# A change to a kernel

A Trainium2 kernel in Tile. Each change is traced through the code before it is run; then its result is given, and at the end why.

## The inputs

The reference program's inputs, by name, type and shape:

~~~text
L0_attn_x: float32 [8, 512, 512]
L0_attn_W_in: float32 [2048, 512]
L0_attn_conv_w: float32 [1024, 1, 4]
L0_attn_conv_b: float32 [1024]
L0_attn_W_x: float32 [33, 1024]
L0_attn_A_log: float32 [1024, 16]
L0_attn_dt_bias: float32 [1024]
L0_attn_out_W: float32 [512, 1024]
L0_attn_D: float32 [1024]
L0_ffn_ln1_w: float32 [512]
L0_ffn_ln2_w: float32 [512]
L0_ffn_Wq: float32 [512, 512]
L0_ffn_Wk: float32 [512, 512]
L0_ffn_Wv: float32 [512, 512]
L0_ffn_Wo: float32 [512, 512]
L0_ffn_A: float32 [512, 16]
L0_ffn_B: float32 [16, 2048]
L0_ffn_W_in_base: float32 [2048, 512]
L0_ffn_W_up_base: float32 [2048, 512]
L0_ffn_W_down: float32 [512, 2048]
~~~

## The kernel

This version passes the check below.

~~~python
import math
from contextlib import ExitStack
import concourse.bass as bass
import concourse.tile as tile
from concourse import mybir
from concourse._compat import with_exitstack
from concourse.bass import ts
from concourse.masks import make_identity
F32 = mybir.dt.float32
AF = mybir.ActivationFunctionType
ALU = mybir.AluOpType
AX = mybir.AxisListType
PSUM = bass.MemoryType.PSUM
DRAM = bass.MemoryType.DRAM
P = 128
NB = 8
S = 512
DM = 512
KT = DM // P
TT = S // P
DI = 1024
ND = DI // P
NS = 16
NH = 16
HD = DM // NH
HG = NH * HD // P
NF = 2048 // P
R = 16
LN_EPS = 1e-5
RMS_EPS = 1e-6
MOD_SCALE = 0.1
MASKED = -1e30
QD = 32
@with_exitstack
def mamba_gated_ffn_kernel(
    ctx: ExitStack,
    tc: tile.TileContext,
    x: bass.AP,
    w_in: bass.AP,
    conv_w: bass.AP,
    conv_b: bass.AP,
    w_x: bass.AP,
    a_log: bass.AP,
    dt_bias: bass.AP,
    out_w: bass.AP,
    d_skip: bass.AP,
    ln1_w: bass.AP,
    ln2_w: bass.AP,
    w_q: bass.AP,
    w_k: bass.AP,
    w_v: bass.AP,
    w_o: bass.AP,
    lora_a: bass.AP,
    lora_b: bass.AP,
    w_ffn: bass.AP,
    out: bass.AP,
):
    nc = tc.nc
    const = ctx.enter_context(tc.tile_pool(name="const", bufs=1))
    dram = ctx.enter_context(tc.tile_pool(name="scratch", bufs=1, space=DRAM))
    scr_x = [dram.tile([P, 2 * KT, S], F32, tag=f"scr_x{b}", name=f"scr_x{b}") for b in range(NB)]
    scr_m = [dram.tile([R, S], F32, tag=f"scr_m{b}", name=f"scr_m{b}") for b in range(NB)]
    scr_p = [dram.tile([2 * NS + 1, S], F32, tag=f"scr_p{b}", name=f"scr_p{b}") for b in range(NB)]
    scr_c = [dram.tile([DI, S], F32, tag=f"scr_c{b}", name=f"scr_c{b}") for b in range(NB)]
    scr_a = dram.tile([NS, DI], F32, tag="scr_a", name="scr_a")
    ident = const.tile([P, P], F32, tag="ident", name="ident")
    make_identity(nc, ident)
    stats = const.tile([P, NB, TT, 2], F32, tag="stats", name="stats")
    with ExitStack() as c1:
        wp = c1.enter_context(tc.tile_pool(name="a_w", bufs=1))
        row = c1.enter_context(tc.tile_pool(name="a_row", bufs=8))
        big = c1.enter_context(tc.tile_pool(name="a_big", bufs=2))
        sm = c1.enter_context(tc.tile_pool(name="a_small", bufs=4))
        pp = c1.enter_context(tc.tile_pool(name="a_p", bufs=8))
        ps_s = c1.enter_context(tc.tile_pool(name="a_ps_s", bufs=2, space=PSUM))
        ps_mm = c1.enter_context(tc.tile_pool(name="a_ps_mm", bufs=2, space=PSUM))
        ps_o = c1.enter_context(tc.tile_pool(name="a_ps_o", bufs=1, space=PSUM))
        xts = {}
        def load_x(b):
            xts[b] = []
            for tt in range(TT):
                xt = row.tile([P, DM], F32, tag="xt", name=f"xt_{b}_{tt}")
                nc.sync.dma_start(xt, x[b, ts(tt, P), :])
                xts[b].append(xt)
        load_x(0)
        ln1 = wp.tile([P, KT], F32, tag="ln1", name="ln1")
        nc.gpsimd.dma_start(ln1, ln1_w)
        ln2 = wp.tile([P, KT], F32, tag="ln2", name="ln2")
        nc.gpsimd.dma_start(ln2, ln2_w)
        a_sb = wp.tile([P, KT, R], F32, tag="a_sb", name="a_sb")
        nc.gpsimd.dma_start(a_sb, lora_a)
        wq = wp.tile([P, HG, KT, P], F32, tag="wq", name="wq")
        wk = wp.tile([P, HG, KT, P], F32, tag="wk", name="wk")
        wv = wp.tile([P, KT, DM], F32, tag="wv", name="wv")
        wo = wp.tile([P, KT, DM], F32, tag="wo", name="wo")
        nc.sync.dma_start(wv, w_v)
        nc.sync.dma_start(wq, w_q)
        nc.sync.dma_start(wk, w_k)
        nc.sync.dma_start(wo, w_o)
        eps_ln = wp.tile([P, 1], F32, tag="eps_ln", name="eps_ln")
        nc.vector.memset(eps_ln, LN_EPS)
        eps_rms = wp.tile([P, 1], F32, tag="eps_rms", name="eps_rms")
        nc.vector.memset(eps_rms, RMS_EPS)
        mask = wp.tile([P, P], F32, tag="mask", name="mask")
        nc.gpsimd.memset(mask, 0.0)
        nc.gpsimd.affine_select(
            out=mask, in_=mask, pattern=[[-1, P]], compare_op=ALU.is_ge,
            fill=MASKED, base=0, channel_multiplier=1,
        )
        woa = wp.tile([P, HG, R], F32, tag="woa", name="woa")
        for hg in range(HG):
            ps = ps_mm.tile([P, 512], F32, tag="mm", name=f"ps_woa_{hg}")
            for jt in range(KT):
                nc.tensor.matmul(
                    ps[:, :R], lhsT=wo[:, jt, ts(hg, P)], rhs=a_sb[:, jt, :],
                    start=(jt == 0), stop=(jt == KT - 1),
                )
            nc.vector.tensor_copy(woa[:, hg, :], ps[:, :R])
        scale = 1.0 / math.sqrt(HD)
        xhT, x1 = {}, {}
        norm, vals, qks, mods, outs = {}, {}, {}, {}, {}
        def normalise(b):
            xt = xts.pop(b)
            mv = sm.tile([P, TT, 2], F32, tag="mv", name=f"mv_{b}")
            for tt in range(TT):
                st = sm.tile([P, nc.vector.BN_STATS_DIM], F32, tag="bn", name=f"bn_{b}_{tt}")
                nc.vector.bn_stats(out=st, in_=xt[tt])
                nc.vector.bn_aggr(out=mv[:, tt, :], in_=st)
            sd = sm.tile([P, TT], F32, tag="sd", name=f"sd_{b}")
            nc.scalar.activation(sd, mv[:, :, 1], AF.Sqrt, bias=eps_ln)
            nc.vector.tensor_copy(stats[:, b, :, 0], mv[:, :, 0])
            nc.vector.reciprocal(stats[:, b, :, 1], sd)
            rstd = stats[:, b, :, 1]
            v2 = sm.tile([P, TT], F32, tag="v2", name=f"v2_{b}")
            nc.vector.tensor_tensor(v2, mv[:, :, 1], rstd, ALU.mult)
            nc.vector.tensor_tensor(v2, v2, rstd, ALU.mult)
            sd2 = sm.tile([P, TT], F32, tag="sd2", name=f"sd2_{b}")
            nc.scalar.activation(sd2, v2, AF.Sqrt, bias=eps_rms)
            rs2 = sm.tile([P, TT], F32, tag="rs2", name=f"rs2_{b}")
            nc.vector.reciprocal(rs2, sd2)
            norm[b] = []
            for tt in range(TT):
                n = row.tile([P, DM], F32, tag="xn", name=f"xn_{b}_{tt}", bufs=5)
                nc.vector.tensor_scalar(
                    n, xt[tt], stats[:, b, tt, 0:1], stats[:, b, tt, 1:2],
                    ALU.subtract, ALU.mult,
                )
                h = row.tile([P, DM], F32, tag="xh", name=f"xh_{b}_{tt}", bufs=5)
                nc.scalar.activation(h, n, AF.Copy, scale=rs2[:, tt : tt + 1])
                norm[b].append((n, h))
            xhT[b] = big.tile([P, 2 * KT, S], F32, tag="xnhT", name=f"xnhT_{b}")
            x1[b] = big.tile([P, KT, S], F32, tag="x1T", name=f"x1T_{b}")
            vals[b] = big.tile([P, TT, DM], F32, tag="v_sb", name=f"v_{b}")
        def turn(b, kt):
            ps = ps_mm.tile([P, 512], F32, tag="mm", name=f"ps_xn_{b}_{kt}")
            for tt in range(TT):
                nc.tensor.transpose(ps[:, ts(tt, P)], norm[b][tt][0][:, ts(kt, P)], ident)
            nc.vector.tensor_copy(xhT[b][:, kt, :], ps)
            ps = ps_mm.tile([P, 512], F32, tag="mm", name=f"ps_xh_{b}_{kt}")
            for tt in range(TT):
                nc.tensor.transpose(ps[:, ts(tt, P)], norm[b][tt][1][:, ts(kt, P)], ident)
            nc.scalar.activation(x1[b][:, kt, :], ps, AF.Copy, scale=ln1[:, kt : kt + 1])
            nc.vector.tensor_scalar(
                xhT[b][:, KT + kt, :], ps, ln2[:, kt : kt + 1], None, ALU.mult
            )
            if kt == KT - 1:
                nc.gpsimd.dma_start(scr_x[b], xhT[b])
        def values(b, tt):
            ps = ps_mm.tile([P, 512], F32, tag="mm", name=f"ps_v_{b}_{tt}")
            for kt in range(KT):
                nc.tensor.matmul(
                    ps, lhsT=x1[b][:, kt, ts(tt, P)], rhs=wv[:, kt, :],
                    start=(kt == 0), stop=(kt == KT - 1),
                )
            nc.scalar.copy(vals[b][:, tt, :], ps)
        def query_key(b, hg, w, nm):
            ps = ps_mm.tile([P, 512], F32, tag="mm", name=f"ps_{nm}_{b}_{hg}")
            for kt in range(KT):
                nc.tensor.matmul(
                    ps, lhsT=w[:, hg, kt, :], rhs=x1[b][:, kt, :],
                    start=(kt == 0), stop=(kt == KT - 1),
                )
            t = pp.tile([P, S], F32, tag=nm, name=f"{nm}_{b}_{hg}", bufs=2)
            if nm == "q":
                nc.scalar.copy(t, ps)
            else:
                nc.vector.tensor_copy(t, ps)
            qks[b, hg, nm] = t
        def probabilities(b, hg, qt, i):
            qT, kT = qks[b, hg, "q"], qks[b, hg, "k"]
            w = (qt + 1) * P
            at = f"{b}_{hg}_{qt}_{i}"
            sc = ps_s.tile([P, 2, 512], F32, tag="s", name=f"s_{at}")
            for n in range(2):
                h = 2 * i + n
                nc.tensor.matmul(
                    sc[:, n, :w], lhsT=qT[ts(h, HD), ts(qt, P)], rhs=kT[ts(h, HD), :w],
                    start=True, stop=True,
                )
            nc.vector.tensor_tensor(
                sc[:, :, qt * P : w], sc[:, :, qt * P : w],
                mask.unsqueeze(1).to_broadcast([P, 2, P]), ALU.add,
            )
            mx = sm.tile([P, 2], F32, tag="mx", name=f"mx_{at}")
            nc.vector.reduce_max(mx, sc[:, :, :w], axis=AX.X)
            nc.vector.tensor_scalar(mx, mx, -scale, None, ALU.mult)
            den = sm.tile([P, 2], F32, tag="den", name=f"den_{at}")
            pr = pp.tile([P, 2, S], F32, tag="p", name=f"p_{at}", bufs=4)
            for n in range(2):
                nc.scalar.activation(
                    pr[:, n, :w], sc[:, n, :w], AF.Exp, bias=mx[:, n : n + 1],
                    scale=scale, accum_out=den[:, n : n + 1],
                )
            nc.vector.reciprocal(den, den)
            for n in range(2):
                nc.vector.tensor_scalar(
                    pr[:, n, :w], pr[:, n, :w], den[:, n : n + 1], None, ALU.mult
                )
            return pr
        def attend(b, hg, qt, i, pr):
            w = (qt + 1) * P
            at = f"{b}_{hg}_{qt}_{i}"
            if (b, hg) not in outs:
                outs[b, hg] = ps_o.tile([P, S], F32, tag="o", name=f"o_ps_{b}_{hg}")
            o_ps = outs[b, hg]
            pts = []
            for n in range(2):
                ps = ps_mm.tile([P, 512], F32, tag="mm", name=f"ps_pt_{at}_{n}")
                for kt in range(qt + 1):
                    nc.tensor.transpose(ps[:, ts(kt, P)], pr[:, n, ts(kt, P)], ident)
                pt = pp.tile([P, S], F32, tag="pt", name=f"pt_{at}_{n}", bufs=6)
                if n == 0:
                    nc.scalar.copy(pt[:, :w], ps[:, :w])
                else:
                    nc.vector.tensor_copy(pt[:, :w], ps[:, :w])
                pts.append(pt)
            for kt in range(qt + 1):
                for n in range(2):
                    h = 2 * i + n
                    nc.tensor.matmul(
                        o_ps[ts(h, HD), ts(qt, P)],
                        lhsT=vals[b][:, kt, hg * P + h * HD : hg * P + (h + 1) * HD],
                        rhs=pts[n][:, ts(kt, P)],
                        start=(kt == 0), stop=(kt == qt),
                    )
            if (qt, i) != (TT - 1, 1):
                return
            if hg == 0:
                mods[b] = ps_o.tile([R, S], F32, tag="mod", name=f"mod_ps_{b}")
            o_sb = pp.tile([P, S], F32, tag="o_sb", name=f"o_{b}_{hg}", bufs=2)
            nc.scalar.copy(o_sb, o_ps)
            nc.tensor.matmul(
                mods[b], lhsT=woa[:, hg, :], rhs=o_sb, start=(hg == 0), stop=(hg == HG - 1)
            )
            if hg == HG - 1:
                modulation(b)
        def modulation(b):
            ha = ps_mm.tile([P, 512], F32, tag="mm", name=f"ps_ha_{b}")
            for kt in range(KT):
                nc.tensor.matmul(
                    ha[:R, :], lhsT=a_sb[:, kt, :], rhs=xhT[b][:, KT + kt, :],
                    start=(kt == 0), stop=(kt == KT - 1),
                )
            th = pp.tile([R, S], F32, tag="mod_t", name=f"mod_t_{b}", bufs=2)
            nc.scalar.activation(th, mods[b], AF.Tanh)
            nc.vector.scalar_tensor_tensor(th, th, MOD_SCALE, ha[:R, :], ALU.mult, ALU.mult)
            nc.gpsimd.dma_start(scr_m[b], th)
        def prepare(b):
            return (
                [lambda: normalise(b)]
                + [lambda kt=kt: turn(b, kt) for kt in range(KT)]
                + [lambda tt=tt: values(b, tt) for tt in range(TT)]
            )
        def project(b, hg):
            query_key(b, hg, wq, "q")
            query_key(b, hg, wk, "k")
        for part in prepare(0):
            part()
        project(0, 0)
        last = None
        for b in range(NB):
            if b + 1 < NB:
                load_x(b + 1)
                parts = prepare(b + 1)
            else:
                parts = []
            for hg in range(HG):
                for qt in range(TT):
                    for i in range(2):
                        pr = probabilities(b, hg, qt, i)
                        if last is not None:
                            attend(*last)
                        last = (b, hg, qt, i, pr)
                        if hg > 0 and parts:
                            parts.pop(0)()
                        if (qt, i) == (2, 0):
                            if hg + 1 < HG:
                                project(b, hg + 1)
                            elif b + 1 < NB:
                                project(b + 1, 0)
        attend(*last)
    wp = ctx.enter_context(tc.tile_pool(name="w", bufs=1))
    wst = ctx.enter_context(tc.tile_pool(name="wst", bufs=2))
    act = ctx.enter_context(tc.tile_pool(name="act", bufs=2))
    xcp = ctx.enter_context(tc.tile_pool(name="xcp", bufs=2 * ND))
    mp = ctx.enter_context(tc.tile_pool(name="mp", bufs=NF))
    scan = ctx.enter_context(tc.tile_pool(name="scan", bufs=9))
    tmp = ctx.enter_context(tc.tile_pool(name="tmp", bufs=2))
    ps_mm = ctx.enter_context(tc.tile_pool(name="ps_mm", bufs=4, space=PSUM))
    ps_y = ctx.enter_context(tc.tile_pool(name="ps_y", bufs=1, space=PSUM))
    ps_a = ctx.enter_context(tc.tile_pool(name="ps_a", bufs=1, space=PSUM))
    def const_tile(shape, name, src):
        t = wp.tile(shape, F32, tag=name, name=name)
        nc.sync.dma_start(t, src)
        return t
    xnt, ht = {}, {}
    def load_xn(b):
        xnt[b] = act.tile([P, KT, S], F32, tag="xnt", name=f"xnt_{b}")
        nc.sync.dma_start(xnt[b], scr_x[b][:, :KT, :])
    def load_h(b):
        ht[b] = act.tile([P, KT, S], F32, tag="ht", name=f"ht_{b}", bufs=1)
        nc.sync.dma_start(ht[b], scr_x[b][:, KT:, :])
        modh[b] = act.tile([2 * QD, S], F32, tag="modh", name=f"modh_{b}", bufs=1)
        for i in range(2):
            nc.sync.dma_start(modh[b][i * QD : i * QD + R, :], scr_m[b])
    xc, gates, mlp, modh, spread, ys = {}, {}, {}, {}, {}, {}
    load_xn(0)
    cw = const_tile([P, ND, 4], "cw", conv_w)
    cb = const_tile([P, ND], "cb", conv_b)
    dsk = const_tile([P, ND], "dsk", d_skip)
    al = scan.tile([P, ND, NS], F32, tag="x", name="al")
    nc.sync.dma_start(al, a_log)
    alt = scan.tile([NS, ND, P], F32, tag="x", name="alt")
    for h in range(2):
        ps = ps_mm.tile([P, 512], F32, tag="mm", name=f"ps_al_{h}")
        for d in range(4):
            nc.tensor.transpose(ps[:NS, ts(d, P)], al[:, 4 * h + d, :], ident)
        nc.vector.tensor_copy(
            alt[:, 4 * h : 4 * h + 4, :], ps[:NS, :].rearrange("n (d p) -> n d p", d=4)
        )
    nc.sync.dma_start(scr_a, alt.rearrange("n d p -> n (d p)"))
    an = wp.tile([P, ND * 4, 4], F32, tag="an", name="an")
    for n in range(NS):
        nc.sync.dma_start(
            an[n * 8 : n * 8 + 8], scr_a[n].rearrange("(g c i) -> c g i", c=8, i=4)
        )
    dtb = const_tile([P, ND], "dtb", dt_bias)
    wx = const_tile([P, ND, 2 * NS + 1], "wx", w_x)
    lob = wp.tile([2 * QD, NF // 2, P], F32, tag="lob", name="lob")
    for i in range(2):
        nc.sync.dma_start(
            lob[i * QD : i * QD + R], lora_b.rearrange("r (f i c) -> i r f c", i=2, c=P)[i]
        )
    nc.vector.tensor_scalar(cw, cw, 0.5, None, ALU.mult)
    nc.vector.tensor_scalar(cb, cb, 0.5, None, ALU.mult)
    nc.scalar.activation(an, an, AF.Exp)
    nc.vector.tensor_scalar(an, an, -1.0, None, ALU.mult)
    ones = wp.tile([P, P], F32, tag="ones", name="ones")
    nc.vector.memset(ones, 1.0)
    dts = wp.tile([P, 1], F32, tag="dts", name="dts")
    nc.vector.reduce_sum(dts, dtb, axis=AX.X)
    ps = ps_mm.tile([P, 512], F32, tag="mm", name="ps_dtb")
    nc.tensor.matmul(ps[:, 0:1], lhsT=ones, rhs=dts, start=True, stop=True)
    mb = wp.tile([P, 1], F32, tag="mb", name="mb")
    nc.vector.tensor_scalar(mb, ps[:, 0:1], 1.0 / DI, None, ALU.mult)
    sel = wp.tile([P, 4, QD], F32, tag="sel", name="sel")
    for i in range(4):
        w = scan.tile([P, NS, QD], F32, tag="x", name=f"sel_{i}")
        nc.gpsimd.memset(w, 0.0)
        nc.gpsimd.affine_select(
            out=w, in_=w, pattern=[[-QD, NS], [-1, QD]], compare_op=ALU.not_equal,
            fill=1.0, base=i, channel_multiplier=4,
        )
        nc.vector.reduce_sum(sel[:, i, :], w.rearrange("p n m -> p m n"), axis=AX.X)
    decay = ps_a.tile([P, 2, S], F32, tag="decay", name="decay")
    nc.vector.memset(decay[:, :, 0:1], 0.0)
    dtb_ps = ps_a.tile([P, S], F32, tag="dtb_ps", name="dtb_ps")
    def in_proj(b, c):
        w = loaded.pop(("win", b, c))
        ps = ps_mm.tile([P, 512], F32, tag="mm", name=f"ps_in_{b}_{c}")
        for kt in range(KT):
            nc.tensor.matmul(
                ps, lhsT=w[:, kt, :], rhs=xnt[b][:, kt, :], start=(kt == 0), stop=(kt == KT - 1)
            )
        return ps
    loaded = {}
    def load_win(b, c):
        w = wst.tile([P, KT, P], F32, tag="win", name=f"win_{b}_{c}", bufs=3)
        nc.sync.dma_start(w, w_in[c])
        loaded["win", b, c] = w
    def load_gu(b, f):
        w = wst.tile([P, 2, KT, P], F32, tag="wgu", name=f"wgu_{b}_{f}", bufs=3)
        nc.sync.dma_start(w, w_ffn[f][:, :2])
        loaded["wgu", b, f] = w
    def load_down(b, m, q):
        w = wst.tile([P, NF // 4, P], F32, tag="wd", name=f"wd_{b}_{m}_{q}", bufs=5)
        nc.sync.dma_start(w, w_ffn[ts(q, NF // 4), :, 2, m, :].rearrange("f p c -> p f c"))
        loaded["wd", b, m, q] = w
    def load_out(b, m):
        w = wst.tile([P, ND, P], F32, tag="wout", name=f"wout_{b}_{m}", bufs=2)
        nc.sync.dma_start(w, out_w[:, :, ts(m, P)])
        loaded["wout", b, m] = w
    def conv_in(b, d):
        st = {}
        def taps():
            ps = st["ps"]
            acc = st["acc"]
            for k in (2, 1, 0):
                sh = 3 - k
                nc.vector.scalar_tensor_tensor(
                    acc[:, sh:], ps[:, : S - sh], cw[:, d, k : k + 1], acc[:, sh:],
                    ALU.mult, ALU.add,
                )
            nc.scalar.activation(ps, acc, AF.Tanh)
        def silu():
            t = xcp.tile([P, S], F32, tag="xc", name=f"xc_{b}_{d}")
            nc.vector.scalar_tensor_tensor(t, st["ps"], 1.0, st["acc"], ALU.add, ALU.mult)
            xc[b, d] = t
        def store():
            nc.sync.dma_start(scr_c[b][ts(d, P), :], xc[b, d])
        def run():
            ps = in_proj(b, d)
            acc = tmp.tile([P, S], F32, tag="conv", name=f"conv_{b}_{d}")
            nc.scalar.activation(acc, ps, AF.Identity, bias=cb[:, d : d + 1], scale=cw[:, d, 3:4])
            st.update(ps=ps, acc=acc)
            return [(1, taps), (2, silu), (4, store)]
        return [(4, [("win", lambda: load_win(b, d))], run)]
    def z_gate(b, d):
        st = {}
        def gate():
            t = tmp.tile([P, S], F32, tag="z", name=f"z_{b}_{d}")
            nc.vector.scalar_tensor_tensor(t, st["th"], 1.0, st["ps"], ALU.add, ALU.mult)
            gates[b, d] = t
        def run():
            ps = in_proj(b, ND + d)
            th = tmp.tile([P, S], F32, tag="th", name=f"zth_{b}_{d}", bufs=3)
            nc.scalar.activation(th, ps, AF.Tanh, scale=0.5)
            st.update(ps=ps, th=th)
            return [(1, gate)]
        return [(4, [("win", lambda: load_win(b, ND + d))], run)]
    def gate_up(b, fp):
        st = {}
        def product(i, which):
            w = loaded["wgu", b, 2 * fp + i]
            ps = ps_mm.tile([P, 512], F32, tag="mm", name=f"ps_gu_{b}_{fp}_{i}_{which}")
            for kt in range(KT):
                nc.tensor.matmul(
                    ps, lhsT=w[:, which, kt, :], rhs=ht[b][:, kt, :],
                    start=(kt == 0), stop=(which == 1 and kt == KT - 1),
                )
            st[i, which] = ps
            return []
        def modulated():
            for i in range(2):
                nc.tensor.matmul(
                    st[i, 0], lhsT=lob[i * QD : i * QD + R, fp, :],
                    rhs=modh[b][i * QD : i * QD + R, :], start=False, stop=True,
                )
            for i in range(2):
                th = tmp.tile([P, S], F32, tag="th", name=f"gth_{b}_{fp}_{i}", bufs=3)
                nc.scalar.activation(th, st[i, 0], AF.Tanh, scale=0.5)
                st["th", i] = th
            return [(1, lambda: gate(0)), (1, lambda: gate(1))]
        def gate(i):
            m = mp.tile([P, S], F32, tag="m", name=f"m_{b}_{2 * fp + i}")
            nc.vector.scalar_tensor_tensor(m, st["th", i], 1.0, st[i, 0], ALU.add, ALU.mult)
            mlp[b, 2 * fp + i] = m
        def up(i):
            m = mlp[b, 2 * fp + i]
            nc.vector.scalar_tensor_tensor(m, m, 0.5, st[i, 1], ALU.mult, ALU.mult)
        def second(i):
            product(i, 1)
            loaded.pop(("wgu", b, 2 * fp + i))
            return [(2, lambda: up(i))]
        return [
            (4, [("wgu", lambda: load_gu(b, 2 * fp))], lambda: product(0, 0)),
            (4, [("wgu", lambda: load_gu(b, 2 * fp + 1))], lambda: product(1, 0)),
            (1, [], modulated),
            (4, [], lambda: second(0)),
            (4, [], lambda: second(1)),
        ]
    def finish(b, m):
        st = {}
        def down(q):
            if q == 0:
                st["acc"] = ps_mm.tile([P, 512], F32, tag="mm", name=f"ps_acc_{b}_{m}")
            w = loaded.pop(("wd", b, m, q))
            for j in range(NF // 4):
                f = q * (NF // 4) + j
                nc.tensor.matmul(
                    st["acc"], lhsT=w[:, j, :], rhs=mlp[b, f], start=(f == 0), stop=(f == NF - 1)
                )
            return [(1, residual)] if q == 3 else []
        def residual():
            f = tmp.tile([P, S], F32, tag="f", name=f"f_{b}_{m}")
            nc.vector.tensor_tensor(f, st["acc"], xnt[b][:, m, :], ALU.add)
            nc.scalar.activation(st["acc"], f, AF.Tanh, scale=0.5)
            st["f"] = f
        def out_proj(q):
            if q == 0:
                st["ps"] = ps_mm.tile([P, 512], F32, tag="mm", name=f"ps_out_{b}_{m}")
            w = loaded["wout", b, m]
            for d in range(4 * q, 4 * q + 4):
                nc.tensor.matmul(
                    st["ps"], lhsT=w[:, d, :], rhs=xc[b, d], start=(d == 0), stop=(d == ND - 1)
                )
            if q == 1:
                loaded.pop(("wout", b, m))
                return [(1, product), (3, turn), (5, add), (7, store)]
            return []
        def product():
            f = st["f"]
            nc.vector.scalar_tensor_tensor(f, st["acc"], 1.0, f, ALU.add, ALU.mult)
            nc.vector.scalar_tensor_tensor(f, f, 0.5, st["ps"], ALU.mult, ALU.mult)
            xt = tmp.tile([P, TT, P], F32, tag="xt", name=f"fx_{b}_{m}")
            nc.sync.dma_start(xt, x[b, :, ts(m, P)].rearrange("(t p) c -> p t c", p=P))
            st["xt"] = xt
        def turn():
            ps = ps_mm.tile([P, 512], F32, tag="mm", name=f"ps_turn_{b}_{m}")
            for tt in range(TT):
                nc.tensor.transpose(ps[:, ts(tt, P)], st["f"][:, ts(tt, P)], ident)
            st["pt"] = ps
        def add():
            xt = st["xt"]
            nc.vector.tensor_tensor(
                xt, st["pt"].rearrange("p (t c) -> p t c", t=TT), xt, ALU.add
            )
        def store():
            nc.sync.dma_start(out[b, :, ts(m, P)].rearrange("(t p) c -> p t c", p=P), st["xt"])
        return [
            (4, [("wd", lambda q=q: load_down(b, m, q))], lambda q=q: down(q)) for q in range(4)
        ] + [
            (4, [("wout", lambda: load_out(b, m))], lambda: out_proj(0)),
            (5, [], lambda: out_proj(1)),
        ]
    def step_size(b):
        st = {}
        W = 2 * NS + 1
        def project(tt):
            if tt == 0:
                st["ps"] = ps_mm.tile([P, 512], F32, tag="mm", name=f"ps_p_{b}")
            for d in range(ND):
                nc.tensor.matmul(
                    st["ps"][:, tt * W : (tt + 1) * W], lhsT=xc[b, d][:, ts(tt, P)],
                    rhs=wx[:, d, :], start=(d == 0), stop=(d == ND - 1),
                )
            return [(1, softplus)] if tt == TT - 1 else []
        def softplus():
            ps = st["ps"][:, : TT * W].rearrange("p (t w) -> p t w", t=TT)
            s = tmp.tile([P, 5, TT], F32, tag="sp", name=f"sp_{b}")
            v, ee, ww, ln, dd = (s[:, i, :] for i in range(5))
            p = tmp.tile([P, TT, W], F32, tag="p", name=f"p_{b}")
            nc.vector.tensor_scalar(v, ps[:, :, W - 1], mb, None, ALU.add)
            nc.scalar.activation(ww, v, AF.Abs)
            nc.scalar.activation(ee, ww, AF.Exp, scale=-1.0)
            nc.vector.tensor_scalar(ww, ee, 1.0, None, ALU.add)
            nc.scalar.activation(ln, ww, AF.Ln)
            nc.vector.tensor_scalar(dd, ww, 1.0, None, ALU.subtract)
            nc.vector.tensor_scalar(ww, dd, 0.0, None, ALU.is_equal)
            nc.vector.tensor_tensor(ln, ln, ww, ALU.add)
            nc.vector.tensor_tensor(dd, dd, ww, ALU.add)
            nc.vector.reciprocal(dd, dd)
            nc.vector.tensor_tensor(ln, ln, dd, ALU.mult)
            nc.vector.tensor_tensor(ln, ln, ee, ALU.mult)
            nc.vector.scalar_tensor_tensor(p[:, :, W - 1], v, 0.0, ln, ALU.max, ALU.add)
            nc.vector.tensor_tensor(
                p[:, :, :NS], ps[:, :, :NS],
                p[:, :, W - 1 : W].to_broadcast([P, TT, NS]), ALU.mult,
            )
            nc.vector.tensor_copy(p[:, :, NS : 2 * NS], ps[:, :, NS : 2 * NS])
            st["p"] = p
        def turn():
            ps = ps_mm.tile([P, 512], F32, tag="mm", name=f"ps_pt_{b}")
            for tt in range(TT):
                nc.tensor.transpose(ps[:W, ts(tt, P)], st["p"][:, tt, :], ident)
            pt = tmp.tile([W, S], F32, tag="pt", name=f"pt_{b}", bufs=1)
            nc.scalar.copy(pt, ps[:W, :])
            nc.sync.dma_start(scr_p[b], pt)
            sb = act.tile([P, S], F32, tag="bb", name=f"bb_{b}")
            nc.sync.dma_start(sb, rows(b, 0))
            sc = act.tile([P, S], F32, tag="cc", name=f"cc_{b}")
            nc.sync.dma_start(sc, rows(b, NS))
            sd = act.tile([P, S], F32, tag="dt", name=f"dt_{b}")
            nc.sync.dma_start(sd, scr_p[b][2 * NS, :].partition_broadcast(P))
            spread[b] = (sb, sc, sd)
            return []
        parts = [(2, [], lambda tt=tt: project(tt)) for tt in range(TT)]
        return parts, [(1, [], turn)]
    def rows(b, at):
        r = scr_p[b][at : at + NS, :]
        return r.unsqueeze(1).to_broadcast([NS, P // NS, S])
    STEPS = ND * 8
    TOTAL = NB * STEPS
    xs = {}
    def place(k):
        b, r = divmod(k, STEPS)
        cbk, r = divmod(r, 8)
        ip, j = divmod(r, 4)
        return b, cbk, j, 2 * ip
    def load_scan(k):
        if k >= TOTAL:
            return
        b, cbk, j, i0 = place(k)
        t = scan.tile([P, 2, S], F32, tag="x", name=f"x_{k}")
        r = scr_c[b][cbk * P + j * QD : cbk * P + (j + 1) * QD, :]
        r = r.rearrange("(c i) t -> c (i t)", i=4)[:, i0 * S : (i0 + 2) * S]
        nc.sync.dma_start(t, r.partition_broadcast(NS))
        xs[k] = t
    def decays(k):
        if k >= TOTAL:
            return
        b, cbk, j, i0 = place(k)
        for n in range(2):
            g = cbk * NS + j * 4 + i0 + n
            nc.scalar.activation(
                decay[:, n, 1:], spread[b][2][:, 1:], AF.Exp, scale=an[:, g // 4, g % 4 : g % 4 + 1]
            )
    def inputs(k):
        if k >= TOTAL:
            return
        b = place(k)[0]
        t = xs[k]
        if k % 2 == 0:
            if k % STEPS == 0:
                nc.scalar.copy(dtb_ps, spread[b][0])
            nc.vector.tensor_tensor(t, t, dtb_ps.unsqueeze(1).to_broadcast([P, 2, S]), ALU.mult)
        else:
            nc.gpsimd.tensor_tensor(
                t, t, spread[b][0].unsqueeze(1).to_broadcast([P, 2, S]), ALU.mult
            )
    def scan_step(k):
        t = xs[k].rearrange("p i t -> p (i t)")
        nc.vector.tensor_tensor_scan(
            t, decay.rearrange("p i t -> p (i t)"), t, 0.0, ALU.mult, ALU.add
        )
    def outputs(k):
        b = place(k)[0]
        t = xs[k]
        nc.gpsimd.tensor_tensor(
            t, t, spread[b][1].unsqueeze(1).to_broadcast([P, 2, S]), ALU.mult
        )
    def sum_states(k):
        b, cbk, _, i0 = place(k)
        if i0 == 0:
            ys[b, cbk] = ps_y.tile([P, S], F32, tag="y", name=f"y_{b}_{cbk}")
        y = ys[b, cbk]
        for n in range(2):
            for j in range(4):
                nc.tensor.matmul(
                    y[ts(j, QD), :], lhsT=sel[:, i0 + n, :], rhs=xs[k - 3 + j][:, n, :],
                    start=(i0 + n == 0), stop=(i0 + n == 3),
                )
        for j in range(4):
            xs.pop(k - 3 + j)
        return [(1, lambda: finish_y(b, cbk))] if i0 == 2 else []
    def finish_y(b, d):
        t, y = xc[b, d], ys.pop((b, d))
        nc.vector.scalar_tensor_tensor(y, t, dsk[:, d : d + 1], y, ALU.mult, ALU.add)
        nc.vector.scalar_tensor_tensor(t, y, 0.5, gates.pop((b, d)), ALU.mult, ALU.mult)
    def batch_parts(b):
        first = []
        if b > 0:
            for m in range(KT):
                first += finish(b - 1, m)
        pairs = [gate_up(b, fp) for fp in range(NF // 2)]
        convs, sizes = [], ([], [])
        if b + 1 < NB:
            convs = [conv_in(b + 1, d) for d in range(ND)]
            sizes = step_size(b + 1)
        rest = list(pairs[0])
        if b + 1 < NB:
            rest.insert(0, (0, [("xn", lambda: load_xn(b + 1))], lambda: []))
        for i in range(1, NF // 2):
            for _ in range(2 if i in (2, 4, 5) else 1):
                if convs:
                    rest += convs.pop(0)
            rest += pairs[i]
            if b + 1 < NB and i == NF // 2 - 3:
                rest += sizes[0]
            if b + 1 < NB and i == NF // 2 - 2:
                rest += sizes[1]
        if b + 1 < NB:
            rest.append((0, [("h", lambda: load_h(b + 1))], lambda: []))
        parts = first + rest
        total = sum(p[0] for p in parts) + 4 * ND
        done, out_, z = 0, [], 0
        for p in parts:
            while z < ND and done >= total * (8 * z) / STEPS:
                out_ += z_gate(b, z)
                done += 4
                z += 1
            out_.append(p)
            done += p[0]
        while z < ND:
            out_ += z_gate(b, z)
            z += 1
        return out_
    queue = []
    limits = {"win": 3, "wgu": 3, "wd": 5, "wout": 2, "xn": 1, "h": 1}
    held = {}
    state = {"load": 0, "run": 0, "chunk": 0}
    later = {}
    def prefetch():
        while state["load"] < min(len(queue), state["run"] + 8):
            for kind, fn in queue[state["load"]][1]:
                if kind == "xn" or kind == "h":
                    if state["load"] > state["run"]:
                        return
                elif sum(held.values()) >= 0 and held.get(kind, 0) >= limits[kind] - 1:
                    return
                held[kind] = held.get(kind, 0) + 1
                fn()
            state["load"] += 1
    def run_part():
        prefetch()
        units, loads, fn = queue[state["run"]]
        state["run"] += 1
        for kind, _ in loads:
            held[kind] -= 1
        for delay, f in fn() or []:
            later.setdefault(state["chunk"] + delay, []).append(f)
        prefetch()
        return units
    def next_chunk():
        state["chunk"] += 1
        for f in later.pop(state["chunk"], []):
            f()
    def flush():
        while later:
            next_chunk()
    for d in range(ND):
        queue.extend(conv_in(0, d))
    sizes = step_size(0)
    while state["run"] < len(queue):
        run_part()
        next_chunk()
    load_h(0)
    flush()
    queue.extend(sizes[0])
    while state["run"] < len(queue):
        run_part()
    flush()
    queue.extend(sizes[1])
    run_part()
    for k in range(6):
        load_scan(k)
    inputs(0)
    inputs(1)
    decays(0)
    bursts = {}
    for b in range(NB):
        n0 = len(queue)
        queue.extend(batch_parts(b))
        total = sum(p[0] for p in queue[n0:])
        done = 0
        for s in range(STEPS):
            k = b * STEPS + s
            for c in range(2):
                next_chunk()
                if c == 0 and k in bursts:
                    for delay, f in sum_states(bursts.pop(k)):
                        later.setdefault(state["chunk"] + delay, []).append(f)
                while state["run"] < len(queue) and done < total * (2 * s + c + 1) / (2 * STEPS):
                    done += run_part()
                if c == 0:
                    load_scan(k + 6)
                    scan_step(k)
                    decays(k + 1)
                    outputs(k)
                    if k % 4 == 3:
                        bursts[k + 2] = k
            inputs(k + 2)
    while bursts:
        k = min(bursts)
        next_chunk()
        for delay, f in sum_states(bursts.pop(k)):
            later.setdefault(state["chunk"] + delay, []).append(f)
        next_chunk()
    flush()
    for m in range(KT):
        queue.extend(finish(NB - 1, m))
    while state["run"] < len(queue):
        run_part()
        next_chunk()
    flush()
def _laid_out(inputs):
    import numpy as np
    a = {k: np.asarray(v) for k, v in inputs.items()}
    def chunks(w):
        return w.reshape(-1, P, w.shape[1] // P, P).transpose(0, 3, 2, 1)
    def inner(w):
        w = w.reshape(w.shape[0] // P, P, *w.shape[1:])
        return w.transpose(1, 0, *range(2, w.ndim))
    down = a["L0_ffn_W_down"].T.reshape(NF, P, 1, KT, P)
    gate = chunks(a["L0_ffn_W_in_base"])[:, :, None]
    up = chunks(a["L0_ffn_W_up_base"])[:, :, None]
    laid = {
        "x": a["L0_attn_x"],
        "w_in": chunks(a["L0_attn_W_in"]),
        "conv_w": inner(a["L0_attn_conv_w"][:, 0, :]),
        "conv_b": inner(a["L0_attn_conv_b"]),
        "w_x": inner(a["L0_attn_W_x"].T),
        "a_log": inner(a["L0_attn_A_log"]),
        "dt_bias": inner(a["L0_attn_dt_bias"]),
        "out_w": inner(a["L0_attn_out_W"].T),
        "d_skip": inner(a["L0_attn_D"]),
        "ln1_w": inner(a["L0_ffn_ln1_w"]),
        "ln2_w": inner(a["L0_ffn_ln2_w"]),
        "w_q": chunks(a["L0_ffn_Wq"]).transpose(1, 0, 2, 3),
        "w_k": chunks(a["L0_ffn_Wk"]).transpose(1, 0, 2, 3),
        "w_v": inner(a["L0_ffn_Wv"].T),
        "w_o": inner(a["L0_ffn_Wo"]),
        "lora_a": inner(a["L0_ffn_A"]),
        "lora_b": a["L0_ffn_B"],
        "w_ffn": np.concatenate([gate, up, down], axis=2),
    }
    return {k: np.ascontiguousarray(v) for k, v in laid.items()}
def kernel(**inputs):
    import concourse.bacc as bacc
    from concourse.bass_utils import run_bass_kernel_spmd
    nc = bacc.Bacc("TRN2", target_bir_lowering=False, num_devices=1)
    arrays, args = {}, []
    for name, a in _laid_out(inputs).items():
        arrays[f"in_{name}"] = a
        args.append(
            nc.dram_tensor(f"in_{name}", a.shape, mybir.dt.from_np(a.dtype), kind="ExternalInput").ap()
        )
    out = nc.dram_tensor("out_0", (NB, S, DM), F32, kind="ExternalOutput").ap()
    with tile.TileContext(nc) as tc:
        mamba_gated_ffn_kernel(tc, *args, out)
    r = run_bass_kernel_spmd(nc, [arrays], core_ids=[0])
    return r.results[0]["out_0"]
~~~

## The check

Each version is built for the chip and then run in the instruction-level simulator with its race detector on. The run must end, and the outputs must be finite and agree with the reference within bounds. A version can fail by a data race, a semaphore race, a deadlock, NaN or inf, wrong values, a read of memory that it has not written, or a refusal by the build. The simulator fills memory that was never written with NaN and refuses most reads of bytes that still belong to an earlier tile. Tile gives a tile its slot at its first write; tiles of one tag take their slots in the order in which the code first writes them, while other ready work may be reordered; a deadlock over slots is found when the kernel is built.

## Change 1, to the kernel above

~~~diff
--- before.py
+++ after.py
@@ -304,11 +304,12 @@
     act = ctx.enter_context(tc.tile_pool(name="act", bufs=2))
     xcp = ctx.enter_context(tc.tile_pool(name="xcp", bufs=2 * ND))
     mp = ctx.enter_context(tc.tile_pool(name="mp", bufs=NF))
-    scan = ctx.enter_context(tc.tile_pool(name="scan", bufs=9))
+    scan = ctx.enter_context(tc.tile_pool(name="scan", bufs=10))
     tmp = ctx.enter_context(tc.tile_pool(name="tmp", bufs=2))
     ps_mm = ctx.enter_context(tc.tile_pool(name="ps_mm", bufs=4, space=PSUM))
     ps_y = ctx.enter_context(tc.tile_pool(name="ps_y", bufs=1, space=PSUM))
     ps_a = ctx.enter_context(tc.tile_pool(name="ps_a", bufs=1, space=PSUM))
+    ctx.enter_context(tc.manual_schedule())
     def const_tile(shape, name, src):
         t = wp.tile(shape, F32, tag=name, name=name)
         nc.sync.dma_start(t, src)
@@ -742,7 +743,7 @@
     flush()
     queue.extend(sizes[1])
     run_part()
-    for k in range(6):
+    for k in range(4):
         load_scan(k)
     inputs(0)
     inputs(1)
@@ -757,18 +758,18 @@
             k = b * STEPS + s
             for c in range(2):
                 next_chunk()
-                if c == 0 and k in bursts:
+                if c == 1 and k in bursts:
                     for delay, f in sum_states(bursts.pop(k)):
                         later.setdefault(state["chunk"] + delay, []).append(f)
                 while state["run"] < len(queue) and done < total * (2 * s + c + 1) / (2 * STEPS):
                     done += run_part()
                 if c == 0:
-                    load_scan(k + 6)
+                    load_scan(k + 4)
                     scan_step(k)
                     decays(k + 1)
                     outputs(k)
                     if k % 4 == 3:
-                        bursts[k + 2] = k
+                        bursts[k + 1] = k
             inputs(k + 2)
     while bursts:
         k = min(bursts)
~~~

### Trace

1. The diff, in order.
- `scan` goes from `bufs=9` to `bufs=10`, giving tag "x" one more SBUF slot.
- `ctx.enter_context(tc.manual_schedule())` is added after the second-phase pools open, so it governs everything that follows.
- The initial `load_scan` count goes from 6 to 4.
- `k in bursts` is tested at `c == 1` instead of `c == 0`.
- The in-loop load becomes `load_scan(k + 4)`.
- `bursts[k + 2]` becomes `bursts[k + 1]`.

2. Are the tiles initialised before use? The prologue loads xs[0..3]. `inputs(0)` and `inputs(1)` use 0 and 1. Trip 0 loads 4, runs `scan_step(0)`, then `inputs(2)`. Trip 1 loads 5 and multiplies 3; trip 2 loads 6 and multiplies 4. Middle trip 100 loads 104 and multiplies 102. At trip 508, k+4 = 512 = TOTAL and the load returns; `inputs` at trip 509 takes 511, loaded at trip 507. Every use has its load.

3. Does the burst read finished tiles? Trip 3 sets bursts[4] = 3 after `outputs(3)`. Trip 4 at c=1 pops it and calls `sum_states(3)`, reading xs[0..3]; all four `outputs` calls stand earlier in code. The group ending at 511 sets bursts[512], which the `while bursts` loop drains. `ps_y` has one buffer: y for block 0 is first written by the burst at trip 4, finished by the burst at trip 8, and read by `finish_y` one chunk later, at trip 9 c=0. The next block starts at trip 12. This closes.

4. How many "x" slots are live in code order? At trip 4, c=0 loads tile 8 while 0..3 still await the c=1 burst: tiles 0..8, nine. After the burst 4..8 remain; trip 8 adds tile 12, again nine. Ten slots cover the peak, so no load needs a slot that only later code frees.

5. Can fixed order starve the four "mm" banks? In `gate_up`, two gate banks are written, then `modulated`, then two up banks. `gate(0)` and `gate(1)` follow one chunk later. A steady batch has about 309 units over 128 chunks, roughly 2.4 per chunk, so four-unit parts seldom share a chunk. The next pair normally comes after those reads. No cycle is shown. What `manual_schedule` does inside the builder is not printed.

6. Does the tenth slot fit? The largest "x" tile is `[P, 2, S]` F32, 2*512*4 = 4096 B, so growth is 4096 B per partition. The total could be near the limit, so bytes are added. The first-phase pools closed with `c1`.
- const: 512 + 256 = 768.
- w: cw 128, cb 32, dsk 32, an 512, dtb 32, wx 1056, lob 4096, ones 512, dts 4, mb 4, sel 512 = 6920.
- wst: win 3*2048, wgu 3*4096, wd 5*2048, wout 2*4096 = 36864.
- act: xnt 2*8192, ht 8192, modh 2048, bb, cc and dt 6*2048 = 38912.
- xcp: 16*2048 = 32768.
- mp: 16*2048 = 32768.
- tmp: conv 4096, z 4096, th 6144, f 4096, xt 4096, sp 160, p 1056, pt 2048 = 25792.
These sum to 174792 without scan.

7. With nine scan slots: 174792 + 36864 = 211656. With ten: 174792 + 40960 = 215752. The Trainium skill's SBUF page gives 224 KiB active per partition less 16 KiB for the DMA-descriptor scratch, about 208 KiB usable: 229376 - 16384 = 212992. The passing code is below that by 1336 B, consistent with its passing. The changed code is above it by 2760 B. Rounding small tiles up to 32 B adds only about 120 B, leaving the old total below and the new one above.

8. Does anything shrink to pay for it? The prefetch depth falls from 6 to 4, but slots are reserved by `bufs`, not by tiles in flight. No other pool's `bufs` or shape changes. PSUM is untouched: mm 4 banks, y 1, decay 2, dtb_ps 1, eight in all.

9. The scan indices, burst timing and slot demand hold, and fixed order shows no cycle. Allocation comes before any execution, and the second-phase SBUF total exceeds usable space on every schedule. The remaining doubt is the skill's "≈" on 208 KiB. The forecast is a build refusal for lack of SBUF space.

Verdict before the run: the build refuses it (chance of passing: 23 in 100).

### Result

The version was refused by the build.

~~~text
ValueError: Not enough space for pool "tmp" with 25.25 kb per partition, max_allocated=0 in MemoryType.SB. There was 22.28125 kb per partition left
  Pool allocated at kernel.py:308
  line 831, in kernel: mamba_gated_ffn_kernel(tc, *args, out)
~~~

## Trying a fix

Step 7 found it. "tmp" needs 25.25 kb and 22.28125 is left: 2.96875 short, less than `scan`'s added 4096 B. Step 4's peak of nine needs no tenth slot. Under fixed order, "wgu" perhaps needs a cut too: after `product(1, 0)`, `prefetch` starts a fourth tile in three slots.

~~~diff
--- before.py
+++ after.py
@@ -305,5 +305,5 @@
     xcp = ctx.enter_context(tc.tile_pool(name="xcp", bufs=2 * ND))
     mp = ctx.enter_context(tc.tile_pool(name="mp", bufs=NF))
-    scan = ctx.enter_context(tc.tile_pool(name="scan", bufs=10))
+    scan = ctx.enter_context(tc.tile_pool(name="scan", bufs=9))
     tmp = ctx.enter_context(tc.tile_pool(name="tmp", bufs=2))
     ps_mm = ctx.enter_context(tc.tile_pool(name="ps_mm", bufs=4, space=PSUM))
@@ -698,5 +698,5 @@
         return out_
     queue = []
-    limits = {"win": 3, "wgu": 3, "wd": 5, "wout": 2, "xn": 1, "h": 1}
+    limits = {"win": 3, "wgu": 2, "wd": 5, "wout": 2, "xn": 1, "h": 1}
     held = {}
     state = {"load": 0, "run": 0, "chunk": 0}
~~~

Nine `scan` slots leave 26.28125 kb for the 25.25 of "tmp". Tiles 0..8 fill them at trip 4, and the burst frees 0..3 before tile 9 loads. With one unstarted "wgu" tile allowed, at most three are live: a pair and the next pair's first. The "mm" peak counts to three, within its four banks, at `turn` and at `second(0)`. The main remaining risk is what `manual_schedule` does inside the builder. Chance of passing: 76 in 100.

The patched version passed the check.

The run confirms that the two hunks together pass; the patched version was not run on a chip. Nine `scan` slots cure the refusal and keep `manual_schedule`, the shorter scan prefetch and the new burst timing. The `limits` hunk was not tested alone and is unproven: "needs a cut too" guesses at the builder's unprinted handling of fixed order. It adds more order than the message calls for and gives up one "wgu" tile of prefetch.

## Why change 1 failed

A pool reserves each tag's `bufs` slots whatever number of tiles is in flight, and the reserved pools together must fit the SBUF left per partition. The rule comes from the message; the Trainium skill's SBUF page supplies the approximate usable total. Before the change, `bufs=9` on `scan` left 26.28125 kb for "tmp"; the tenth slot takes 4 kb of it, and "tmp" needs 25.25. The patched version passes with `manual_schedule` and the new burst timing in place, so the refusal needed neither of them to be undone.

On a chip. The build refuses this version, so no program exists and nothing reaches a chip.

The trace in hindsight. Steps 6 to 8 decided it: pool sums in bytes, and slots reserved whatever the prefetch depth.

Step 7 is off: "below that by 1336 B" is 1056 B by the message, and "above it by 2760 B" is 3040 B. The 280 B gap is 120 B of padding, which the step estimated but left out of its totals, plus 160 B by which the real budget lies under 212992; the printed code does not account for those.

Step 1's "governs everything that follows" was a guess about `manual_schedule`, and step 5 rested on unprinted builder behaviour. The patched version passed with that call present and with nine slots, which matches step 4's peak of nine. No run showed a second fault. Step 9's "fixed order shows no cycle" rests on counts of tag "x", the one `ps_y` buffer and the "mm" banks: the trace never counted "wgu", where the changed code issues a fourth tile's load after `product(1, 0)`, before `second(0)` has made the last use of the oldest of three.

To carry over. When a pool's `bufs` grows in a kernel whose SBUF is nearly full, add every open pool in bytes, padding included, against the usable space; a shallower prefetch does not give back reserved slots.
